# A change to a kernel

A Trainium2 kernel in raw Bass. Each change is traced through the code before it is run; then its result is given, and at the end why.

## The inputs

From the reference program:

~~~python
kernel_name = 'mk_conv_attn_hybrid_d4_conv_nhwc256_r4_5ef033'
~~~

The reference program's inputs, by name, type and shape:

~~~text
x: float32 [2, 16, 16, 64]
L0_conv_W_lk: float32 [64, 64]
L0_conv_W_rk: float32 [64, 64]
L0_conv_W_lv: float32 [64, 64]
L0_conv_W_rv: float32 [64, 64]
L0_conv_W_out: float32 [64, 64]
L0_conv_ln_agg_g: float32 [64]
L0_conv_ln_agg_b: float32 [64]
L0_conv_W1: float32 [64, 128]
L0_conv_b1: float32 [128]
L0_conv_W2: float32 [128, 64]
L0_conv_b2: float32 [64]
L0_conv_ln2_g: float32 [64]
L0_conv_ln2_b: float32 [64]
L1_conv_Wq: float32 [64, 64]
L1_conv_q_bias: float32 [64]
L1_conv_Wk: float32 [64, 64]
L1_conv_Wv: float32 [64, 64]
L1_conv_v_bias: float32 [64]
L1_conv_Wo: float32 [64, 64]
L1_conv_bo: float32 [64]
L2_attn_Wq: float32 [64, 512]
L2_attn_Wk: float32 [64, 512]
L2_attn_Wv: float32 [64, 512]
L2_attn_Wu: float32 [512, 64]
L2_attn_bu: float32 [64]
L2_ffn_Wr: float32 [64, 8]
L2_ffn_br: float32 [8]
L2_ffn_ln_g: float32 [8, 64]
L2_ffn_ln_b: float32 [8, 64]
L2_ffn_W1: float32 [8, 64, 256]
L2_ffn_b1: float32 [8, 256]
L2_ffn_W2: float32 [8, 256, 64]
L2_ffn_b2: float32 [8, 64]
L3_attn_norm_w: float32 [6, 64]
L3_attn_in_proj_w: float32 [6, 64, 256]
L3_attn_conv_w: float32 [6, 128, 4]
L3_attn_conv_b: float32 [6, 128]
L3_attn_x_proj_w: float32 [6, 128, 48]
L3_attn_dt_proj_w: float32 [6, 16, 128]
L3_attn_dt_proj_b: float32 [6, 128]
L3_attn_A_log: float32 [6, 128, 16]
L3_attn_D: float32 [6, 128]
L3_attn_out_proj_w: float32 [6, 128, 64]
L3_attn_norm_f_w: float32 [64]
L3_ffn_Wr: float32 [64, 8]
L3_ffn_br: float32 [8]
L3_ffn_W1: float32 [8, 64, 128]
L3_ffn_b1: float32 [8, 128]
L3_ffn_W2: float32 [8, 128, 64]
L3_ffn_b2: float32 [8, 64]
L3_ffn_gamma: float32 [64]
L3_ffn_beta: float32 [64]
~~~

## The kernel

This version passes the check below. Parts that the changes do not touch are left out, as marked.

~~~python
from contextlib import ExitStack
import numpy as np
import concourse.bass as bass
from concourse import mybir
F32 = mybir.dt.float32
BF16 = mybir.dt.bfloat16
ALU = mybir.AluOpType
ACT = mybir.ActivationFunctionType
AX = mybir.AxisListType
P = 128
B, GRID, D = 2, 16, 64
N = GRID * GRID
HALF = N // P
NG = HALF * B
H8 = 8
NE = 8
HID2 = 256
NL, DI, DS, RANK = 6, 128, 16, 16
SG = 4
NSG = DS // SG
UNITS = NL * B
EPS = 1e-5
CAPACITY = 80.0
CLAMP = 40.0
# ... lines 25 to 28 left out
def quadratics():
    roots = LOG1P.roots()
    upper = sorted((r for r in roots if r.imag > 0), key=lambda r: r.real)
    k2 = float(LOG1P.coef[-1]) ** (1.0 / len(upper))
    k = k2 ** 0.5
    return [(k, -k * r.real, k2 * r.imag ** 2) for r in upper]
class Columns:
    def __init__(self, blocks):
        self.at, self.size = {}, 0
        for name, n in blocks:
            self.at[name] = (self.size, n)
            self.size += n
    def of(self, tensor, name, rows=P):
        a, n = self.at[name]
        return tensor[0:rows, a:a + n]
CONST = Columns([("ident", P), ("heads", P), ("pairs", P), ("rope", 4 * N),
# ... lines 45 to 50 left out
WM = Columns([("inu", P), ("cw", 2 * P), ("inz", P), ("xp", 112), ("dtw", P), ("out", D),
              ("alog", DS), ("cb", 1), ("dtb", 1), ("d", 1), ("norm", 1)])
ROWS = Columns([(n, D) for n in ("agg_g", "agg_b", "b2", "ln2_g", "ln2_b", "vb", "bo", "bu", "normf",
                                 "gamma", "beta")] + [("br2", NE), ("br3", NE)])
def hybrid(nc, x, const, w0, w1, w2, w3, w5, wm, rows, out):
    ctx = ExitStack()
    with ctx:
        def sb(name, shape, dt=F32):
            return ctx.enter_context(nc.sbuf_tensor(name, shape, dt))
        sems = {}
        def sem(name):
            if name not in sems:
                sems[name] = ctx.enter_context(nc.semaphore(name))
            return sems[name]
# ... lines 65 to 69 left out
        X = sb("X", [P, HALF, B, D])
        Y = sb("Y", [P, HALF, B, D])
        Z = sb("Z", [P, HALF, B, D])
# ... lines 73 to 82 left out
        PS = ctx.enter_context(nc.psum_tensor("PS", [P, 8, 512], F32))
# ... lines 84 to 86 left out
        def row(name):
            n = ROWS.at[name][1]
            return ROWS.of(rowt, name).unsqueeze(1).to_broadcast([P, NG, n])
        def groups(tm):
            return tm[:].rearrange("p a b c -> p (a b) c")
        Xg, Yg, Zg = groups(X), groups(Y), groups(Z)
        def half_tm(tm, a):
            return tm[:, a].rearrange("p b c -> p (b c)")
# ... lines 95 to 134 left out
        uc, gz, dt, dtu, yg = (two(n, [P, N]) for n in ("uc", "gz", "dt", "dtu", "yg"))
        sp_u, sp_m = two("sp_u", [P, N]), two("sp_m", [P, N])
        ht = two("ht", [P, N + 4])
        hs2 = two("hs2", [P, HALF, P])
        xds, stack = two("xds", [P, N]), two("stack", [P, N], BF16)
        rest = sb("rest", [96, N])
        wcv, alog, amat = two("wcv", [P, 2 * P]), two("alog", [P, DS]), two("amat", [P, DS])
# ... lines 142 to 145 left out
        uz = PS[:, 6].rearrange("p (t n) -> p t n", t=2)
        xd, dtp = PS[0:112, 7, 0:N], PS[:, 7, N:2 * N]
        hidp, tr = PS[:, 7, 0:P].rearrange("p (a c) -> p a c", a=HALF), PS[:, 7, P:P + N]
        def layer_loaded(eng, i, s):
            eng.wait_ge(sem(f"ld_wm{(s // 2) % 2}"), i * 16 + 16 * (s // 4 + 1))
# ... lines 151 to 177 left out
        def _(pe):
            def to_T2(src, dst, ready, count, done):
                pe.wait_ge(sem(ready), count)
                for a in range(HALF):
                    last = pe.transpose(dst[:, a * P:(a + 1) * P], half_tm(src, a), ident)
                last.then_inc(sem(done), 1)
# ... lines 184 to 256 left out
            def r_scores(i):
                if i == 0:
                    pe.wait_ge(sem("r_rope"), 2)
                pe.wait_ge(sem("r_qm"), i + 1)
                for a in range(2):
                    last = pe.matmul(PS[:, i % 2, a * N:(a + 1) * N], qm[:, i, a * P:(a + 1) * P], roped[:, 1],
                                     start=True, stop=True)
                return last
            def r_values(i):
                b, h = divmod(i, H8)
                g, j = 2 * b + h // 4, 32 * (h % 4)
                if i == 0:
                    pe.wait_ge(sem("r_vs"), 3)
                for m in range(2):
                    last = pe.matmul(PS[j:j + 32, 4 + g // 2, (g % 2) * N:(g % 2 + 1) * N], vpad[:, m, b, h],
                                     probsT[:, i % 2, m], start=(m == 0), stop=(m == 1))
                return last
# ... lines 274 to 297 left out
            def a_scores(i):
                b, h = divmod(i, H8)
                c = h // 2
                if i == 0:
                    pe.wait_ge(sem("a_k"), 4)
                for a in range(2):
                    last = pe.matmul(PS[:, i % 2, a * N:(a + 1) * N], qz[:, c, h % 2, b, a * P:(a + 1) * P],
                                     kT[:, c, b], start=True, stop=True)
                return last
            def a_values(i):
                b, h = divmod(i, H8)
                c, j = h // 2, 64 * (h % 2)
                if i == 0:
                    pe.wait_ge(sem("a_vs"), NG)
                for m in range(2):
                    last = pe.matmul(PS[j:j + 64, 4 + c, b * N:(b + 1) * N], v2[:, m, b, h * D:(h + 1) * D],
                                     probsT[:, i % 2, m], start=(m == 0), stop=(m == 1))
                return last
# ... lines 316 to 328 left out
                last = pe.matmul(PS[:, 1, e:e + 1], w1raw[0:64, e * P:(e + 1) * P],
                                 W3.of(w3t, "b")[0:64, e // 2:e // 2 + 1], start=True, stop=True)
            last.then_inc(sem("x_b1"), 1)
            to_T2(Y, PS[:, 2, 0:N], "ln_norm", 4 * NG, "x_T")
            to_T2(Z, PS[:, 3, 0:N], "ln_norm", 5 * NG, "x_nT")
            pe.wait_ge(sem("x_Ts"), 1)
            for a in range(HALF):
                for b in range(B):
                    g = a * B + b
                    last = pe.matmul(PS[:, b, 32 + a * NE:32 + (a + 1) * NE], T2a[64 * b:64 * b + 64, a * P:(a + 1) * P],
                                     W3.of(w3t, "wr")[64 * b:64 * b + 64], start=True, stop=True)
            last.then_inc(sem("x_logit"), 1)
            pe.wait_ge(sem("x_nTs"), B)
            pe.wait_ge(sem("x_w1g"), NE)
            for e in range(2 * NE):
                if e >= 4:
                    pe.wait_ge(sem("x_gelu"), e - 3)
                pe.matmul(PS[:, 4 + e % 4], w1g[:, e * P:(e + 1) * P], both, start=True, stop=True)\
                    .then_inc(sem("x_h"), 1)
            pe.wait_ge(sem("x_shift"), 1)
            w2x = W3.of(w3t, "w2").rearrange("p (e c) -> p e c", e=2 * NE)
            for pair in range(4):
                for r in range(2):
                    for ch in range(2):
                        e = (2 * pair + r) * 2 + ch
                        pe.wait_ge(sem("x_gelu"), e + 1)
                        last = pe.matmul(PS[64 * r:64 * r + 64, pair], w2x[:, e],
                                         hid[:, e].rearrange("p b n -> p (b n)"), start=(ch == 0), stop=(ch == 1))
                last.then_inc(sem("x_y"), 1)
            pe.wait_ge(sem("x_w"), 1)
            for g in range(NG):
                a, b = divmod(g, B)
                last = pe.transpose(PS[0:NE, 4, b * N + a * P:b * N + (a + 1) * P], rt(64 + g * NE, NE), ident)
            last.then_inc(sem("x_wT"), 1)
            pe.wait_ge(sem("x_wTs"), 1)
            selE = CONST.of(cst, "experts", NE).rearrange("p (t n) -> p t n", t=4)
            for pair in range(4):
                bank = 5 + pair % 2
                if pair >= 2:
                    pe.wait_ge(sem("x_wide"), pair - 1)
                pe.matmul(PS[:, bank], selE[:, pair], wT, start=True, stop=True).then_inc(sem("x_wbc"), 1)
            pe.wait_ge(sem("x_yw"), 4)
            for g in range(NG):
                a, b = divmod(g, B)
                cols = slice(b * N + a * P, b * N + (a + 1) * P)
                pe.matmul(PS[:, 7, g * D:(g + 1) * D], wT[:, cols], W3.of(w3t, "b2", NE), start=True, stop=False)
                for pair in range(4):
                    last = pe.matmul(PS[:, 7, g * D:(g + 1) * D], yT[:, pair, cols], CONST.of(cst, "fold"),
                                     start=False, stop=(pair == 3))
            last.then_inc(sem("x_out"), 1)
            def prep_transpose(u, k, b):
                pe.wait_ge(sem("m_hs"), u + 1)
                for a in range(HALF):
                    last = pe.transpose(tr[:, a * P:(a + 1) * P], hs2[b][:, a], ident)
                last.then_inc(sem("m_tr"), 1)
            def prep_in(u, k, b, layers):
                pe.wait_ge(sem("m_ht"), u * 2 + 2)
                pe.wait_ge(sem("m_wc"), layers)
                pe.matmul(uz[:, 0], wcv[k][:, 0:P], ht[b][:, 3:3 + N], start=True, stop=False)
                pe.matmul(uz[:, 0], wcv[k][:, P:2 * P], ht[b][:, 1:1 + N], start=False, stop=True)
                pe.matmul(uz[:, 1], WM.of(wmt[k], "inz", 64), ht[b][0:64, 3:3 + N], start=True, stop=True)\
                    .then_inc(sem("m_uz"), 1)
            def prep_x(u, k, b):
                pe.wait_ge(sem("m_uc"), u + 1)
                pe.matmul(xd, WM.of(wmt[k], "xp"), uc[b][:], start=True, stop=True).then_inc(sem("m_xd"), 1)
            def prep_dt(u, k, b):
                pe.wait_ge(sem("m_hi"), u + 1)
                pe.matmul(dtp, WM.of(wmt[k], "dtw")[96:112], xds[b][96:112], start=True, stop=True).then_inc(sem("m_dtp"), 1)
            def spread_b(u, b, g):
                if g is not None:
                    if g == 0:
                        pe.wait_ge(sem("m_stack"), u + 1)
                    for c in range(SG // 2):
                        for s in range(2):
                            last = pe.matmul(PS[:, c, s * N:(s + 1) * N],
                                             pick_b[0:96, SG * g + 2 * c + s:SG * g + 2 * c + s + 1]
                                             .to_broadcast([96, P]), stack[b][0:96], start=True, stop=True)
                    last.then_inc(sem("m_B"), 1)
            def spread_c(u, b, g):
                for c in range(SG // 2):
                    for s in range(2):
                        col = DS + SG * g + 2 * c + s
                        last = pe.matmul(PS[:, 2 + c, s * N:(s + 1) * N],
                                         pick_b[0:96, col:col + 1].to_broadcast([96, P]), stack[b][0:96],
                                         start=True, stop=True)
                last.then_inc(sem("m_C"), 1)
            def sum_y(u, b, g):
                pe.wait_ge(sem("m_hc"), u * NSG + g + 1)
                for s in range(SG):
                    last = pe.matmul(yps[b], ident, hc[g % 2][:, s],
                                     start=(g == 0 and s == 0), stop=(g == NSG - 1 and s == SG - 1))
                last.then_inc(sem("m_y"), 1)
            def out_proj(u, k, b):
                pe.wait_ge(sem("m_gate"), u + 1)
                for a in range(HALF):
                    last = pe.matmul(hidp[:, a], yg[b][:, a * P:(a + 1) * P], WM.of(wmt[k], "out"),
                                     start=True, stop=True)
                last.then_inc(sem("m_hid"), 1)
            def pe_step(i, s, first=False, last=False):
                u = i * 4 + s
                k, b = (s // 2) % 2, s % 2
                nk, nb = ((s + 1) // 2) % 2, (s + 1) % 2
                pk = ((s - 1) // 2) % 2
                for g in range(NSG):
                    if g > 0:
                        pe.wait_ge(sem("m_dbu"), u * NSG + g)
                    elif not first:
                        pe.wait_ge(sem("m_dbu"), u * NSG)
                    spread_b(u, b, g)
                    if g == 0:
                        if not first:
                            pe.wait_ge(sem("m_hc"), u * NSG)
                    else:
                        pe.wait_ge(sem("m_hc"), u * NSG + g)
                    spread_c(u, b, g)
                    if g > 0:
                        sum_y(u, b, g - 1)
                    elif not first:
                        sum_y(u + -1, nb, NSG - 1)
                    if g == 0 and not first:
                        out_proj(u + -1, pk, nb)
                    if not last:
                        if g == 1:
                            prep_transpose(u + 1, nk, nb)
                            prep_in(u + 1, nk, nb, i * 2 + (s + 1) // 2 + 1)
                        if g == 3:
                            prep_x(u + 1, nk, nb)
                            prep_dt(u + 1, nk, nb)
            prep_transpose(0, 0, 0)
            prep_in(0, 0, 0, 1)
            prep_x(0, 0, 0)
            prep_dt(0, 0, 0)
            pe_step(0, 0, first=True)
            with pe.Fori(0, 2) as i:
                for s in range(1, 5):
                    pe_step(i, s)
            for s in range(9, 12):
                pe_step(0, s, last=(s == 11))
            sum_y(UNITS - 1, 1, NSG - 1)
            out_proj(UNITS - 1, 1, 1)
            to_T2(Y, PS[:, 0, 0:N], "ln_norm", 7 * NG, "y_T")
            pe.wait_ge(sem("y_mean"), 1)
            pe.wait_ge(sem("ld_w5"), 16)
            pe.matmul(PS[:, 1, 0:B * NE], small[:, 16:17].to_broadcast([P, P]), W5.of(w5t, "wr"),
                      start=True, stop=True).then_inc(sem("y_logit"), 1)
            pe.wait_ge(sem("y_Ts"), B)
            for e in range(NE):
                if e >= 4:
                    pe.wait_ge(sem("y_gelu"), e - 3)
                pe.matmul(PS[:, (2, 3, 6, 7)[e % 4]], W5.of(w5t, "w1")[:, e * P:(e + 1) * P], both,
                          start=True, stop=True).then_inc(sem("y_h"), 1)
            pe.wait_ge(sem("y_w2w"), 2)
            for b in range(B):
                for e in range(NE):
                    pe.wait_ge(sem("y_gelu"), e + 1)
                    last = pe.matmul(PS[64 * b:64 * b + 64, 4, 0:N], w2w[:, b, e], hid5[:, e, b],
                                     start=(e == 0), stop=(e == NE - 1))
            last.then_inc(sem("y_y"), 1)
            pe.wait_ge(sem("y_ys"), 1)
            pe.wait_ge(sem("y_b2w"), 1)
            for a in range(HALF):
                last = pe.matmul(PS[:, 5, a * P:(a + 1) * P], T2b[:, a * P:(a + 1) * P], ident,
                                 start=True, stop=False)
                last = pe.matmul(PS[:, 5, a * P:(a + 1) * P], y_ones, y_b2w, start=False, stop=True)
            last.then_inc(sem("y_out"), 1)
        @block.vector
        def _(v):
            def ln(j, src, dst, gain=None, shift=None):
                for g in range(NG):
                    v.bn_stats(stats[:, j, g], src[:, g]).then_inc(sem("ln_stats"), 1)
                for g in range(NG):
                    v.wait_ge(sem("ln_stats"), j * NG + g + 1)
                    v.bn_aggr(mv[:, j, g], stats[:, j, g]).then_inc(sem("ln_aggr"), 1)
                v.wait_ge(sem("ln_rstd"), j + 1)
                for g in range(NG):
                    v.tensor_scalar(dst[:, g], src[:, g], mv[:, j, g, 0:1], rstd[:, j, g:g + 1],
                                    ALU.subtract, ALU.mult).then_inc(sem("ln_norm"), 1)
                if gain is not None:
                    v.wait_ge(sem("ld_rows"), 16)
                    v.wait_ge(sem("ln_norm"), (j + 1) * NG)
                    v.tensor_tensor(dst, dst, row(gain), ALU.mult).then_inc(sem("ln_out"), 1)
                    v.wait_ge(sem("ln_out"), {0: 1, 1: 3, 7: 5}[j])
                    v.tensor_tensor(dst, dst, row(shift), ALU.add).then_inc(sem("ln_out"), 1)
            def apart(src, done):
                for b in range(B):
                    v.tensor_copy(T2d[64 * b:64 * b + 64, b], src[64 * b:64 * b + 64]).then_inc(sem(done), 1)
            steps = [0]
            def chain(ins):
                steps[0] += 1
                ins.then_inc(sem("v_chain"), 1)
                v.wait_ge(sem("v_chain"), steps[0])
            v.wait_ge(sem("e_xT"), 1)
            v.tensor_copy(T2a[:], PS[:, 0, 0:N]).then_inc(sem("e_xTs"), 1)
            v.wait_ge(sem("e_projs"), 1)
            def outer(dst, left, right, h):
                l = left.rearrange("p (x a) -> p a x", a=GRID)[:, :, 8 * h:8 * h + 8]
                r = right.rearrange("p (a y) -> p a y", a=GRID)
                return (edge(dst, h).rearrange("p a (x y) -> p a x y", y=GRID),
                        l.unsqueeze(3).to_broadcast([P, GRID, 8, GRID]),
                        r.unsqueeze(2).to_broadcast([P, GRID, 8, GRID]))
# ... lines 529 to 572 left out
            v.wait_ge(sem("ld_const"), 16)
            bias = ("qb", "qsb")
            for t in range(2):
                v.wait_ge(sem("r_proj"), t + 1)
                for s in range(2):
                    src = PS[:, t, s * N:(s + 1) * N]
                    if t == 0:
                        v.scalar_tensor_tensor(ropet[:, t, s], src, W1.of(w1t, bias[s]), rope[:, 2 * t + s],
                                               ALU.add, ALU.mult).then_inc(sem("r_half"), 1)
                    else:
                        v.tensor_tensor(ropet[:, t, s], src, rope[:, 2 * t + s], ALU.mult)\
                            .then_inc(sem("r_half"), 1)
# ... lines 585 to 642 left out
            def over(ap, n=NG):
                return ap.unsqueeze(2).to_broadcast([P, n, NE])
            def softmax_shift(dst, src, top, n):
                chain(v.tensor_reduce(top, per(src, n), AX.X, ALU.max))
                chain(v.tensor_tensor(per(dst, n), per(src, n), over(top, n), ALU.subtract))
            def top2(mask, p, n, gt, eq):
                sh = [P, n, NE, NE]
                mine = per(p, n).unsqueeze(3).to_broadcast(sh)
                other = per(p, n).unsqueeze(2).to_broadcast(sh)
                view = lambda t: t.rearrange("p (g e j) -> p g e j", g=n, e=NE)
                before = CONST.of(cst, "before").rearrange("p (e j) -> p e j", e=NE).unsqueeze(1).to_broadcast(sh)
                chain(v.tensor_tensor(view(gt), other, mine, ALU.is_gt))
                chain(v.tensor_tensor(view(eq), other, mine, ALU.is_equal))
                chain(v.tensor_tensor(view(eq), view(eq), before, ALU.mult))
                chain(v.tensor_tensor(gt, gt, eq, ALU.add))
                chain(v.tensor_reduce(mask, view(gt), AX.X, ALU.add))
                chain(v.tensor_scalar(mask, mask, 1.5, None, ALU.is_lt))
            lg, pr, wts, msk = rt(0, 32), rt(32, 32), rt(64, 32), rt(96, 32)
            sc4, gt2, eq2 = rt(128, 4), rt(160, 256), rt(416, 256)
            v.wait_ge(sem("x_logit"), 1)
            for b in range(B):
                chain(v.tensor_tensor(lg.rearrange("p (a b e) -> p a b e", a=HALF, b=B)[:, :, b],
                                      PS[:, b, 32:48].rearrange("p (a e) -> p a e", a=HALF),
                                      ROWS.of(rowt, "br2").unsqueeze(1).to_broadcast([P, HALF, NE]), ALU.add))
            softmax_shift(lg, lg, sc4, NG)
            v.sem_inc(sem("x_shift"), 1)
            v.wait_ge(sem("x_exp"), 1)
            chain(v.tensor_reduce(sc4, per(pr), AX.X, ALU.add))
            chain(v.reciprocal(sc4, sc4))
            chain(v.tensor_tensor(per(pr), per(pr), over(sc4), ALU.mult))
            top2(msk, pr, NG, gt2, eq2)
            chain(v.tensor_tensor(wts, msk, pr, ALU.mult))
            chain(v.tensor_reduce(sc4, per(wts), AX.X, ALU.add))
            chain(v.reciprocal(sc4, sc4))
            v.tensor_tensor(per(wts), per(wts), over(sc4), ALU.mult).then_inc(sem("x_w"), 1)
            v.wait_ge(sem("x_wT"), 1)
            v.tensor_copy(wT, PS[0:NE, 4]).then_inc(sem("x_wTs"), 1)
            wide = lambda n: big[:, 14336 + 512 * (n % 2):14336 + 512 * (n % 2 + 1)]
            for pair in range(4):
                v.wait_ge(sem("x_wide"), pair + 1)
                v.wait_ge(sem("x_y"), pair + 1)
                v.tensor_tensor(yT[:, pair], wide(pair), PS[:, pair], ALU.mult).then_inc(sem("x_yw"), 1)
            v.wait_ge(sem("x_out"), 1)
            chain(v.tensor_tensor(Xg, Xg, PS[:, 7, 0:NG * D].rearrange("p (g c) -> p g c", g=NG), ALU.add))
            ln(5, Xg, Yg)
            v.wait_ge(sem("ln_norm"), 6 * NG)
            def prep_clamp(u, k, b):
                v.wait_ge(sem("m_uz"), u + 1)
                v.tensor_scalar(xz[b][:, 0], uz[:, 0], WM.of(wmt[k], "cb"), -CLAMP, ALU.add, ALU.max)\
                    .then_inc(sem("m_x"), 1)
                v.tensor_scalar(xz[b][:, 1], uz[:, 1], -CLAMP, None, ALU.max).then_inc(sem("m_x"), 1)
            def gate(u, k, b):
                v.wait_ge(sem("m_y"), u * NSG + NSG)
                v.scalar_tensor_tensor(yg[b][:], uc[b][:], WM.of(wmt[k], "d"), yps[b],
                                       ALU.mult, ALU.add).then_inc(sem("m_yd"), 1)
                v.wait_ge(sem("m_yd"), u + 1)
                v.wait_ge(sem("m_gz"), u + 1)
                v.tensor_tensor(yg[b][:], yg[b][:], gz[b][:], ALU.mult).then_inc(sem("m_gate"), 1)
            def residual(u, b):
                v.wait_ge(sem("m_hid"), u + 1)
                v.tensor_tensor(Y[:, :, b], Y[:, :, b], hidp, ALU.add).then_inc(sem("m_res"), 1)
            def prep_dt(u, b):
                for q, (_, _, cq) in enumerate(quadratics()):
                    v.wait_ge(sem("m_q"), u * 4 + q + 1)
                    if q > 0:
                        v.wait_ge(sem("m_poly"), u * 4 + q)
                    src = sp_u[b][:] if q == 0 else dt[b][:]
                    v.scalar_tensor_tensor(dt[b][:], sp_q[b][:, q], cq, src, ALU.add, ALU.mult)\
                        .then_inc(sem("m_poly"), 1)
                v.wait_ge(sem("m_poly"), u * 4 + 4)
                v.wait_ge(sem("m_relu"), u + 1)
                v.tensor_tensor(dt[b][:], dt[b][:], sp_m[b][:], ALU.add).then_inc(sem("m_dt"), 1)
                v.wait_ge(sem("m_dt"), u + 1)
                v.wait_ge(sem("m_uc"), u + 1)
                v.tensor_tensor(dtu[b][:], dt[b][:], uc[b][:], ALU.mult).then_inc(sem("m_dtu"), 1)
            def v_step(i, s, first=False, last=False):
                u = i * 4 + s
                k, b = (s // 2) % 2, s % 2
                nk, nb = ((s + 1) // 2) % 2, (s + 1) % 2
                pk = ((s - 1) // 2) % 2
                prep_dt(u, b)
                for g in range(NSG):
                    v.wait_ge(sem("m_B"), u * NSG + g + 1)
                    if g == 0:
                        v.wait_ge(sem("m_dtu"), u + 1)
                    Bv = PS[:, 0:2].rearrange("p c (s n) -> p (c s) n", n=N)
                    Cv = PS[:, 2:4].rearrange("p c (s n) -> p (c s) n", n=N)
                    v.tensor_tensor(dbu[g % 2][:], dtu[b][:].unsqueeze(1).to_broadcast([P, SG, N]), Bv, ALU.mult)\
                        .then_inc(sem("m_dbu"), 1)
                    v.wait_ge(sem("m_dbu"), u * NSG + g + 1)
                    v.wait_ge(sem("m_da"), u * NSG + g + 1)
                    flat = lambda t: t.rearrange("p s n -> p (s n)")
                    v.tensor_tensor_scan(flat(hst[g % 2][:]), flat(da[b][:, SG * g:SG * g + SG]),
                                         flat(dbu[g % 2][:]), 0.0, ALU.mult, ALU.add).then_inc(sem("m_h"), 1)
                    if g == 0 and not first:
                        gate(u + -1, pk, nb)
                    v.wait_ge(sem("m_h"), u * NSG + g + 1)
                    v.wait_ge(sem("m_C"), u * NSG + g + 1)
                    v.tensor_tensor(hc[g % 2][:], hst[g % 2][:], Cv, ALU.mult).then_inc(sem("m_hc"), 1)
                    if g == 0 and not first:
                        residual(u + -1, nb)
                    if g == 2 and not last:
                        prep_clamp(u + 1, nk, nb)
            prep_clamp(0, 0, 0)
            v_step(0, 0, first=True)
            with v.Fori(0, 2) as i:
                for s in range(1, 5):
                    v_step(i, s)
            for s in range(9, 12):
                v_step(0, s, last=(s == 11))
            gate(UNITS - 1, 1, 1)
            residual(UNITS - 1, 1)
            v.wait_ge(sem("m_res"), UNITS)
            chain(v.tensor_tensor(Zg, Yg, Yg, ALU.mult))
            v.tensor_reduce(small[:, 0:4], Zg, AX.X, ALU.add).then_inc(sem("n_sum"), 1)
            v.wait_ge(sem("n_rstd"), 1)
            for g in range(NG):
                v.scalar_tensor_tensor(Zg[:, g], Yg[:, g], small[:, 8 + g:9 + g], ROWS.of(rowt, "normf"),
                                       ALU.mult, ALU.mult).then_inc(sem("n_out"), 1)
            v.wait_ge(sem("n_out"), NG)
            chain(v.tensor_tensor(Xg, Xg, Zg, ALU.add))
            ln(6, Xg, Yg)
            v.wait_ge(sem("y_T"), 1)
            chain(v.tensor_reduce(small[:, 15:16], PS[:, 0, 0:N], AX.X, ALU.add))
            v.tensor_scalar(small[:, 16:17], small[:, 15:16], 1.0 / N, None, ALU.mult).then_inc(sem("y_mean"), 1)
            apart(PS[:, 0, 0:N], "y_Ts")
            lg, pr, wts, msk = (small[:, 32 + 16 * t:48 + 16 * t] for t in range(4))
            sc2, gt2, eq2 = small[:, 96:98], small[:, 128:256], small[:, 256:384]
            load, br = small[:, 100:108], ROWS.of(rowt, "br3")
            v.wait_ge(sem("y_logit"), 1)
            chain(v.tensor_tensor(per(lg, B), per(PS[:, 1, 0:B * NE], B),
                                  br.unsqueeze(1).to_broadcast([P, B, NE]), ALU.add))
            softmax_shift(lg, lg, sc2, B)
            v.sem_inc(sem("y_shift"), 1)
            v.wait_ge(sem("y_exp"), 1)
            chain(v.tensor_reduce(sc2, per(pr, B), AX.X, ALU.add))
            chain(v.reciprocal(sc2, sc2))
            chain(v.tensor_tensor(per(pr, B), per(pr, B), over(sc2, B), ALU.mult))
            chain(v.tensor_tensor(load, pr[:, 0:NE], pr[:, NE:2 * NE], ALU.add))
            chain(v.tensor_scalar(load, load, N / CAPACITY, None, ALU.mult))
            chain(v.reciprocal(load, load))
            chain(v.tensor_scalar(load, load, 1.0, None, ALU.min))
            chain(v.tensor_tensor(per(lg, B), per(pr, B), load.unsqueeze(1).to_broadcast([P, B, NE]), ALU.mult))
            softmax_shift(lg, lg, sc2, B)
            v.sem_inc(sem("y_shift"), 1)
            v.wait_ge(sem("y_exp"), 2)
            chain(v.tensor_reduce(sc2, per(pr, B), AX.X, ALU.add))
            chain(v.reciprocal(sc2, sc2))
            chain(v.tensor_tensor(per(pr, B), per(pr, B), over(sc2, B), ALU.mult))
            top2(msk, pr, B, gt2, eq2)
            softmax_shift(lg, pr, sc2, B)
            v.sem_inc(sem("y_shift"), 1)
            v.wait_ge(sem("y_exp"), 3)
            chain(v.tensor_tensor(wts, wts, msk, ALU.mult))
            chain(v.tensor_reduce(sc2, per(wts, B), AX.X, ALU.add))
            chain(v.reciprocal(sc2, sc2))
            chain(v.tensor_tensor(per(wts, B), per(wts, B), over(sc2, B), ALU.mult))
            w2y = W5.of(w5t, "w2").rearrange("p (e c) -> p e c", e=NE)
            for b in range(B):
                v.tensor_tensor(w2w[:, b], w2y, wts[:, b * NE:(b + 1) * NE].unsqueeze(2).to_broadcast([P, NE, D]),
                                ALU.mult).then_inc(sem("y_w2w"), 1)
            chain(v.tensor_tensor(per(lg[0:NE], B), per(wts[0:NE], B),
                                  ident[0:NE, 0:NE].unsqueeze(1).to_broadcast([NE, B, NE]), ALU.mult))
            chain(v.tensor_reduce(sc2[0:NE], per(lg[0:NE], B), AX.X, ALU.add))
            chain(v.tensor_tensor(y_b2w.rearrange("p (b c) -> p b c", b=B),
                                  W5.of(w5t, "b2", NE).unsqueeze(1).to_broadcast([NE, B, D]),
                                  sc2[0:NE].unsqueeze(2).to_broadcast([NE, B, D]), ALU.mult))
            v.memset(y_ones, 1.0).then_inc(sem("y_b2w"), 1)
# ... lines 811 to 818 left out
        def _(act):
            act.preload_act_table_set("natural_log_exp_and_others")
            copy = lambda dst, src, **kw: act.activation(dst, src, ACT.Copy, **kw)
            def root(j):
                act.wait_ge(sem("ln_aggr"), (j + 1) * NG)
                act.activation(lnv[:, j], mv[:, j, :, 1], ACT.Ln, bias=eps_t[:]).then_inc(sem("ln_log"), 1)
                act.wait_ge(sem("ln_log"), j + 1)
                act.activation(rstd[:, j], lnv[:, j], ACT.Exp, scale=-0.5).then_inc(sem("ln_rstd"), 1)
# ... lines 827 to 836 left out
            act.wait_ge(sem("f0_h"), 1)
            act.activation(mlp_hid.rearrange("p b n -> p (b n)"), PS[:, 3], ACT.Relu, bias=W0.of(w0t, "b1"))\
                .then_inc(sem("f0_relu"), 1)
            root(1)
            act.wait_ge(sem("g_var"), 1)
            act.activation(small[:, 6:7], small[:, 5:6], ACT.Ln, bias=eps_t[:]).then_inc(sem("g_log"), 1)
            act.wait_ge(sem("g_log"), 1)
            act.activation(small[:, 7:8], small[:, 6:7], ACT.Exp, scale=-0.5).then_inc(sem("g_rstd"), 1)
            def attention(base):
                n = B * H8
                for i in range(n + 1):
                    if i < n:
# ... lines 849 to 851 left out
                        for a in range(2):
                            act.activation(probs[:, i % 2, a], PS[:, i % 2, a * N:(a + 1) * N], ACT.Exp,
                                           bias=rowmax[:, i, a:a + 1], accum_out=rowsum[:, i, a:a + 1])\
                                .then_inc(sem("h_exp"), 1)
                    if i >= 1:
                        act.wait_ge(sem("h_t"), base + i)
                        if i >= 3:
                            act.wait_ge(sem("h_av"), base + i - 2)
                        copy(probsT[:, (i - 1) % 2].rearrange("p a n -> p (a n)"), PS[:, 2 + (i - 1) % 2])\
                            .then_inc(sem("h_pT"), 1)
            attention(0)
            act.wait_ge(sem("h_av"), B * H8)
            copy(opad[:, 2:4].rearrange("p g n -> p (g n)"), PS[:, 5]).then_inc(sem("r_oT"), 1)
            root(2)
            for c in range(4):
                act.wait_ge(sem("a_proj"), c + 1)
                for j in range(2):
                    copy(qz[64 * j:64 * j + 64, c, j].rearrange("p b n -> p (b n)"), PS[64 * j:64 * j + 64, c],
                         scale=D ** -0.5).then_inc(sem("a_q"), 1)
            attention(B * H8)
            act.wait_ge(sem("h_av"), 2 * B * H8)
            for c in range(2, 4):
                copy(oT[:, c].rearrange("p b n -> p (b n)"), PS[:, 4 + c]).then_inc(sem("a_oT"), 1)
            root(3)
            root(4)
            act.wait_ge(sem("x_shift"), 1)
            act.activation(rt(32, 32), rt(0, 32), ACT.Exp).then_inc(sem("x_exp"), 1)
            act.wait_ge(sem("x_b1s"), 1)
            for e in range(2 * NE):
                act.wait_ge(sem("x_h"), e + 1)
                act.activation(hid[:, e].rearrange("p b n -> p (b n)"), PS[:, 4 + e % 4], ACT.Gelu,
                               bias=b1e[:, e:e + 1]).then_inc(sem("x_gelu"), 1)
            for pair in range(4):
                act.wait_ge(sem("x_wbc"), pair + 1)
                if pair >= 2:
                    act.wait_ge(sem("x_yw"), pair - 1)
                copy(big[:, 14336 + 512 * (pair % 2):14336 + 512 * (pair % 2 + 1)], PS[:, 5 + pair % 2])\
                    .then_inc(sem("x_wide"), 1)
            act.preload_act_table_set("natural_log_exp_and_others")
            root(5)
            def prep_norm(u, k, b, ready=None):
                if ready is None:
                    act.wait_ge(sem("m_res"), u + -1)
                else:
                    act.wait_ge(sem(ready[0]), ready[1])
                for a in range(HALF):
                    act.activation(sqs[:, a], Y[:, a, b], ACT.Square, accum_out=ssq[b][:, a:a + 1])\
                        .then_inc(sem("m_ssq"), 1)
                act.wait_ge(sem("m_ssq"), u * 2 + 2)
                act.activation(lrt[b][:], ssq[b][:], ACT.Ln, scale=1.0 / D, bias=eps_t[:]).then_inc(sem("m_log"), 1)
                act.wait_ge(sem("m_log"), u + 1)
                act.activation(rms[b][:], lrt[b][:], ACT.Exp, scale=-0.5).then_inc(sem("m_rms"), 1)
            def prep_ht(u, k, b):
                act.wait_ge(sem("m_tr"), u + 1)
                for c in range(2):
                    rows_ = slice(64 * c, 64 * c + 64)
                    act.activation(ht[b][rows_, 3 + c:3 + c + N], tr[rows_], ACT.Copy,
                                   scale=WM.of(wmt[k], "norm")[rows_]).then_inc(sem("m_ht"), 1)
            def prep_sig(u, k, b):
                for s in range(2):
                    act.wait_ge(sem("m_x"), u * 2 + s + 1)
                    act.activation(sg[b][:, s], xz[b][:, s], ACT.Exp, scale=-1.0).then_inc(sem("m_s1"), 1)
                    act.wait_ge(sem("m_s1"), u * 2 + s + 1)
                    act.activation(sg[b][:, s], sg[b][:, s], ACT.Ln, bias=1.0).then_inc(sem("m_s2"), 1)
                    act.wait_ge(sem("m_s2"), u * 2 + s + 1)
                    act.activation(sg[b][:, s], sg[b][:, s], ACT.Exp, scale=-1.0).then_inc(sem("m_sig"), 1)
            def prep_xd(u, k, b):
                act.wait_ge(sem("m_xd"), u + 1)
                act.activation(xds[b][0:112], xd, ACT.Copy).then_inc(sem("m_xds"), 1)
                act.activation(stack[b][0:96], xd[0:96], ACT.Copy).then_inc(sem("m_hi"), 1)
            def prep_softplus(u, k, b):
                act.wait_ge(sem("m_dtp"), u + 1)
                dtb = WM.of(wmt[k], "dtb")
                act.activation(sp_u[b][:], dtp, ACT.Abs, bias=dtb).then_inc(sem("m_abs"), 1)
                act.activation(sp_m[b][:], dtp, ACT.Relu, bias=dtb).then_inc(sem("m_relu"), 1)
                act.wait_ge(sem("m_abs"), u + 1)
                act.activation(sp_u[b][:], sp_u[b][:], ACT.Exp, scale=-1.0).then_inc(sem("m_u"), 1)
                act.wait_ge(sem("m_u"), u + 1)
                for q, (kq, bq, _) in enumerate(quadratics()):
                    act.activation(sp_q[b][:, q], sp_u[b][:], ACT.Square, scale=kq, bias=quad_t[:, q:q + 1])\
                        .then_inc(sem("m_q"), 1)
            def decay(u, k, b, layers):
                act.wait_ge(sem("m_dt"), u + 1)
                act.wait_ge(sem("m_a"), layers)
                for g in range(NSG):
                    for s in range(SG):
                        n = SG * g + s
                        last = act.activation(da[b][:, n, 1:N], dt[b][:, 1:N], ACT.Exp, scale=amat[k][:, n:n + 1])
                    last.then_inc(sem("m_da"), 1)
            def prep_weights(u, k, b):
                if b == 0:
                    act.activation(alog[k][:], WM.of(wmt[k], "alog"), ACT.Exp).then_inc(sem("m_alog"), 1)
            def a_step(i, s, first=False, last=False):
                u = i * 4 + s
                k, b = (s // 2) % 2, s % 2
                nk, nb = ((s + 1) // 2) % 2, (s + 1) % 2
                decay(u, k, b, i * 2 + s // 2 + 1)
                if not last:
                    if nb == 0:
                        layer_loaded(act, i, s + 1)
                    prep_weights(u + 1, nk, nb)
                    prep_norm(u + 1, nk, nb, ("ln_norm", 6 * NG) if first else None)
                    prep_ht(u + 1, nk, nb)
                    prep_sig(u + 1, nk, nb)
                    prep_xd(u + 1, nk, nb)
                    prep_softplus(u + 1, nk, nb)
            act.wait_ge(sem("ld_wm0"), 16)
            prep_weights(0, 0, 0)
            prep_norm(0, 0, 0, ("ln_norm", 6 * NG))
            prep_ht(0, 0, 0)
            prep_sig(0, 0, 0)
            prep_xd(0, 0, 0)
            prep_softplus(0, 0, 0)
            a_step(0, 0, first=True)
            with act.Fori(0, 2) as i:
                for s in range(1, 5):
                    a_step(i, s)
            for s in range(9, 12):
                a_step(0, s, last=(s == 11))
            act.wait_ge(sem("n_sum"), 1)
            act.activation(small[:, 4:8], small[:, 0:4], ACT.Ln, scale=1.0 / D, bias=eps_t[:])\
                .then_inc(sem("n_log"), 1)
            act.wait_ge(sem("n_log"), 1)
            act.activation(small[:, 8:12], small[:, 4:8], ACT.Exp, scale=-0.5).then_inc(sem("n_rstd"), 1)
            root(6)
            slg, spr, swt = small[:, 32:48], small[:, 48:64], small[:, 64:80]
            for n, dst in enumerate((spr, spr, swt)):
                act.wait_ge(sem("y_shift"), n + 1)
                act.activation(dst, slg, ACT.Exp).then_inc(sem("y_exp"), 1)
            for e in range(NE):
                act.wait_ge(sem("y_h"), e + 1)
                act.activation(hid5[:, e].rearrange("p b n -> p (b n)"), PS[:, (2, 3, 6, 7)[e % 4]], ACT.Gelu,
                               bias=W5.of(w5t, "b1")[:, e:e + 1]).then_inc(sem("y_gelu"), 1)
            act.preload_act_table_set("natural_log_exp_and_others")
            root(7)
        @block.gpsimd
        def _(pool):
            for q, (_, bq, _) in enumerate(quadratics()):
                pool.memset(quad_t[:, q:q + 1], bq).then_inc(sem("consts0"), 1)
            pool.memset(zero_t[:], 0.0).then_inc(sem("consts0"), 1)
            pool.memset(T2d[:], 0.0).then_inc(sem("consts0"), 1)
            pool.memset(eps_t[:], EPS).then_inc(sem("consts"), 1)
            for h in range(2):
                if h == 0:
                    pool.wait_ge(sem("e_projs"), 2)
                l = proj[:, 2].rearrange("p (x a) -> p a x", a=GRID)[:, :, 8 * h:8 * h + 8]
                r = proj[:, 3].rearrange("p (a y) -> p a y", a=GRID)
                pool.tensor_tensor(edge(lvrv, h).rearrange("p a (x y) -> p a x y", y=GRID),
# ... lines 1000 to 1017 left out
            def prep_weights(i, s, k):
                layer_loaded(pool, i, s)
                pool.tensor_tensor(wcv[k][:].rearrange("p (t n) -> p t n", t=2),
                                   WM.of(wmt[k], "inu").unsqueeze(1).to_broadcast([P, 2, P]),
                                   WM.of(wmt[k], "cw").rearrange("p (t n) -> p t n", t=2), ALU.mult)\
                    .then_inc(sem("m_wc"), 1)
                pool.wait_ge(sem("m_alog"), i * 2 + s // 2 + 1)
                pool.tensor_tensor(amat[k][:], zero_t[:].to_broadcast([P, DS]), alog[k][:], ALU.subtract)\
                    .then_inc(sem("m_a"), 1)
            def prep_scale(u, b):
                pool.wait_ge(sem("m_rms"), u + 1)
                sh = [P, HALF, 2, D]
                pool.tensor_tensor(hs2[b][:].rearrange("p a (c e) -> p a c e", c=2),
                                   Y[:, :, b].unsqueeze(2).to_broadcast(sh),
                                   rms[b][:].unsqueeze(2).unsqueeze(3).to_broadcast(sh), ALU.mult)\
                    .then_inc(sem("m_hs"), 1)
            def prep_uc(u, b):
                pool.wait_ge(sem("m_sig"), u * 2 + 1)
                pool.tensor_tensor(uc[b][:], xz[b][:, 0], sg[b][:, 0], ALU.mult).then_inc(sem("m_uc"), 1)
            def prep_gz(u, b):
                pool.wait_ge(sem("m_stack"), u + 1)
                pool.wait_ge(sem("m_sig"), u * 2 + 2)
                pool.tensor_tensor(gz[b][:], xz[b][:, 1], sg[b][:, 1], ALU.mult).then_inc(sem("m_gz"), 1)
            def prep_stack(u, b):
                pool.wait_ge(sem("m_hi"), u + 1)
                pool.wait_ge(sem("m_xds"), u + 1)
                pool.tensor_tensor(rest[:], xds[b][0:96], stack[b][0:96], ALU.subtract).then_inc(sem("m_split"), 1)
                pool.wait_ge(sem("m_split"), u * 3 + 1)
                pool.tensor_tensor(stack[b][32:64], rest[32:64], zero_t[32:64].to_broadcast([32, N]),
                                   ALU.add).then_inc(sem("m_split"), 1)
                pool.wait_ge(sem("m_split"), u * 3 + 2)
                pool.tensor_tensor(stack[b][64:96], rest[64:96], zero_t[64:96].to_broadcast([32, N]),
                                   ALU.add).then_inc(sem("m_split"), 1)
                pool.wait_ge(sem("m_split"), u * 3 + 3)
                pool.tensor_tensor(stack[b][64:96], rest[64:96], stack[b][64:96], ALU.subtract)\
                    .then_inc(sem("m_stack"), 1)
            def p_prep(i, s):
                u, k, b = i * 4 + s, (s // 2) % 2, s % 2
                if b == 0:
                    prep_weights(i, s, k)
                prep_scale(u, b)
                prep_uc(u, b)
                prep_stack(u, b)
                prep_gz(u, b)
# ... lines 1062 to 1091 left out
def twice(w):
    return np.concatenate([w, w], axis=0)
def diagonal(w):
    z = np.zeros_like(w)
    return np.concatenate([np.concatenate([w, z], 1), np.concatenate([z, w], 1)], 0)
def packed(columns, parts):
    out = np.zeros((P, columns.size), np.float32)
    for name, value in parts.items():
        value = np.asarray(value, np.float32)
        columns.of(out, name, value.shape[0])[:] = value
    return out
def laid_out(i):
# ... lines 1104 to 1128 left out
    for n in range(NL):
# ... lines 1130 to 1135 left out
        layers.append(packed(WM, {
            "inu": twice(m["in_proj_w"][n][:, :DI]), "cw": cw, "inz": m["in_proj_w"][n][:, DI:],
            "xp": np.concatenate([xp[:, RANK:]] * 3 + [xp[:, :RANK]], axis=1), "dtw": dtw,
            "out": m["out_proj_w"][n], "alog": m["A_log"][n], "cb": col(m["conv_b"][n]),
            "dtb": col(m["dt_proj_b"][n]), "d": col(m["D"][n]), "norm": twice(col(m["norm_w"][n]))}))
    rows = np.concatenate([np.asarray(i[n]).reshape(-1) for n in (
        "L0_conv_ln_agg_g", "L0_conv_ln_agg_b", "L0_conv_b2", "L0_conv_ln2_g", "L0_conv_ln2_b", "L1_conv_v_bias",
        "L1_conv_bo", "L2_attn_bu", "L3_attn_norm_f_w", "L3_ffn_gamma", "L3_ffn_beta", "L2_ffn_br",
        "L3_ffn_br")])
    return {"x": np.ascontiguousarray(i["x"]), "const": constants(), "w0": w0, "w1": w1, "w2": w2, "w3": w3,
            "w5": w5, "wm": np.stack(layers), "rows": rows}
def kernel(**inputs):
    import concourse.bacc as bacc
    from concourse.bass_utils import run_bass_kernel_spmd
    arrays = laid_out({n: np.asarray(v) for n, v in inputs.items()})
    nc = bacc.Bacc("TRN2", target_bir_lowering=False, num_devices=1)
    args = [nc.dram_tensor("in_" + n, a.shape, F32, kind="ExternalInput").ap() for n, a in arrays.items()]
    out = nc.dram_tensor("out", (B, GRID, GRID, D), F32, kind="ExternalOutput").ap()
    hybrid(nc, *args, out)
    r = run_bass_kernel_spmd(nc, [{"in_" + n: a for n, a in arrays.items()}], core_ids=[0])
    return r.results[0]["out"]
~~~

## The check

Each version is built for the chip and then run in the instruction-level simulator with its race detector on. The run must end, and the outputs must be finite and agree with the reference within bounds. A version can fail by a data race, a semaphore race, a deadlock, NaN or inf, wrong values, a read of memory that it has not written, or a refusal by the build. The simulator fills memory that was never written with NaN and refuses most reads of bytes that still belong to an earlier tile.

## Change 1, to the kernel above

~~~diff
--- before.py
+++ after.py
@@ -392,7 +392,7 @@
                 pe.wait_ge(sem("m_uc"), u + 1)
                 pe.matmul(xd, WM.of(wmt[k], "xp"), uc[b][:], start=True, stop=True).then_inc(sem("m_xd"), 1)
             def prep_dt(u, k, b):
-                pe.wait_ge(sem("m_hi"), u + 1)
+                pe.wait_ge(sem("m_xds"), u + 1)
                 pe.matmul(dtp, WM.of(wmt[k], "dtw")[96:112], xds[b][96:112], start=True, stop=True).then_inc(sem("m_dtp"), 1)
             def spread_b(u, b, g):
                 if g is not None:
@@ -430,30 +430,24 @@
                 nk, nb = ((s + 1) // 2) % 2, (s + 1) % 2
                 pk = ((s - 1) // 2) % 2
                 for g in range(NSG):
-                    if g > 0:
+                    if g == 0 and not first:
+                        sum_y(u + -1, nb, NSG - 1)
+                    if g > 0 or not first:
                         pe.wait_ge(sem("m_dbu"), u * NSG + g)
-                    elif not first:
-                        pe.wait_ge(sem("m_dbu"), u * NSG)
                     spread_b(u, b, g)
-                    if g == 0:
-                        if not first:
-                            pe.wait_ge(sem("m_hc"), u * NSG)
-                    else:
+                    if g == 0 and not first:
+                        out_proj(u + -1, pk, nb)
+                    if g > 0 or not first:
                         pe.wait_ge(sem("m_hc"), u * NSG + g)
                     spread_c(u, b, g)
+                    if g == 1 and not last:
+                        prep_transpose(u + 1, nk, nb)
+                        prep_in(u + 1, nk, nb, i * 2 + (s + 1) // 2 + 1)
                     if g > 0:
                         sum_y(u, b, g - 1)
-                    elif not first:
-                        sum_y(u + -1, nb, NSG - 1)
-                    if g == 0 and not first:
-                        out_proj(u + -1, pk, nb)
-                    if not last:
-                        if g == 1:
-                            prep_transpose(u + 1, nk, nb)
-                            prep_in(u + 1, nk, nb, i * 2 + (s + 1) // 2 + 1)
-                        if g == 3:
-                            prep_x(u + 1, nk, nb)
-                            prep_dt(u + 1, nk, nb)
+                    if g == 3 and not last:
+                        prep_x(u + 1, nk, nb)
+                        prep_dt(u + 1, nk, nb)
             prep_transpose(0, 0, 0)
             prep_in(0, 0, 0, 1)
             prep_x(0, 0, 0)
@@ -721,6 +715,8 @@
                 nk, nb = ((s + 1) // 2) % 2, (s + 1) % 2
                 pk = ((s - 1) // 2) % 2
                 prep_dt(u, b)
+                if not first:
+                    gate(u + -1, pk, nb)
                 for g in range(NSG):
                     v.wait_ge(sem("m_B"), u * NSG + g + 1)
                     if g == 0:
@@ -735,13 +731,11 @@
                     v.tensor_tensor_scan(flat(hst[g % 2][:]), flat(da[b][:, SG * g:SG * g + SG]),
                                          flat(dbu[g % 2][:]), 0.0, ALU.mult, ALU.add).then_inc(sem("m_h"), 1)
                     if g == 0 and not first:
-                        gate(u + -1, pk, nb)
+                        residual(u + -1, nb)
                     v.wait_ge(sem("m_h"), u * NSG + g + 1)
                     v.wait_ge(sem("m_C"), u * NSG + g + 1)
                     v.tensor_tensor(hc[g % 2][:], hst[g % 2][:], Cv, ALU.mult).then_inc(sem("m_hc"), 1)
-                    if g == 0 and not first:
-                        residual(u + -1, nb)
-                    if g == 2 and not last:
+                    if g == 1 and not last:
                         prep_clamp(u + 1, nk, nb)
             prep_clamp(0, 0, 0)
             v_step(0, 0, first=True)
@@ -918,18 +912,19 @@
             def prep_xd(u, k, b):
                 act.wait_ge(sem("m_xd"), u + 1)
                 act.activation(xds[b][0:112], xd, ACT.Copy).then_inc(sem("m_xds"), 1)
-                act.activation(stack[b][0:96], xd[0:96], ACT.Copy).then_inc(sem("m_hi"), 1)
+                act.wait_ge(sem("m_xds"), u + 1)
+                act.activation(stack[b][0:96], xds[b][0:96], ACT.Copy).then_inc(sem("m_hi"), 1)
             def prep_softplus(u, k, b):
                 act.wait_ge(sem("m_dtp"), u + 1)
                 dtb = WM.of(wmt[k], "dtb")
                 act.activation(sp_u[b][:], dtp, ACT.Abs, bias=dtb).then_inc(sem("m_abs"), 1)
-                act.activation(sp_m[b][:], dtp, ACT.Relu, bias=dtb).then_inc(sem("m_relu"), 1)
                 act.wait_ge(sem("m_abs"), u + 1)
                 act.activation(sp_u[b][:], sp_u[b][:], ACT.Exp, scale=-1.0).then_inc(sem("m_u"), 1)
                 act.wait_ge(sem("m_u"), u + 1)
                 for q, (kq, bq, _) in enumerate(quadratics()):
                     act.activation(sp_q[b][:, q], sp_u[b][:], ACT.Square, scale=kq, bias=quad_t[:, q:q + 1])\
                         .then_inc(sem("m_q"), 1)
+                act.activation(sp_m[b][:], dtp, ACT.Relu, bias=dtb).then_inc(sem("m_relu"), 1)
             def decay(u, k, b, layers):
                 act.wait_ge(sem("m_dt"), u + 1)
                 act.wait_ge(sem("m_a"), layers)
~~~

### Trace

1. The hunks, in diff order.
- PE `prep_dt`: the wait moves from `m_hi` to `m_xds`; it touches `xds[b][96:112]` and `dtp` in bank 7.
- `pe_step`: `sum_y(u-1, nb, 3)` moves ahead of the first `spread_b`; `out_proj(u-1)` moves between `spread_b` and `spread_c`; `prep_transpose`/`prep_in` move ahead of `sum_y(u,b,0)`. The g=3 order stays. Banks 0-3, 6, 7 and `yps`.
- `v_step`: `gate(u-1)` moves to directly after `prep_dt(u,b)`; `residual(u-1)` moves ahead of the `m_h` wait at g=0; `prep_clamp(u+1)` moves from g=2 to g=1.
- ACT `prep_xd`: `stack` is copied from `xds`, behind a new `m_xds` wait.
- ACT `prep_softplus`: the `Relu` on `dtp` becomes the last instruction.

2. `m_xds` in PE `prep_dt`. Both `xd` (bank 7, columns 0:256) and `dtp` (256:512) share a bank, and the Trainium skill's page on PSUM says two engines on one bank and quadrant collide even at disjoint columns. Can PE write `dtp` while ACT still reads `xd`? The one remaining ACT read is `act.activation(xds[b][0:112], xd, ACT.Copy).then_inc(sem("m_xds"), 1)`. The second copy now reads SBUF. The wait for `u+1` therefore covers the last PSUM read and also the write of rows 96:112.

3. The new ACT read of `xds[b][0:96]`. The same engine wrote it one instruction earlier; `act.wait_ge(sem("m_xds"), u + 1)` stands between. Unit 0 gives 1 and the wait is 1; unit 11 gives 12 and the wait is 12. The source is the fp32 copy, so the BF16 rounding has the same input. Pool waits for `m_hi` and `m_xds` before `rest`. The old `stack[b]` is read by `spread_c` of u-2 in PE order before the `prep_x` of u that releases ACT.

4. `Relu` last. Vector waits for `m_relu` at `u+1` before it adds `sp_m`, so no data is missed. ACT needs nothing from vector between the squares and the Relu. Does the longer read of bank 7 meet a PE write? After `prep_dt(u)` at g=3 of step u-1, PE runs `sum_y`, `spread_b` (banks 0 and 1), then `out_proj(u-1)`, which writes `hidp` in bank 7. It waits for `m_gate` at u. Vector reaches that gate only after `prep_dt(u,b)`, whose text has `v.wait_ge(sem("m_relu"), u + 1)`. So `m_gate` = u implies the Relu of unit u has finished. For the first step there is no `out_proj`; the next bank 7 write is `prep_transpose(1)` at g=1, after `m_dbu` ≥ 1, which follows `m_dtu` and so the Relu. This depends on `gate` standing after `prep_dt`, and it does.

5. Cycle check at g=0, u=1. PE `sum_y(0,0,3)` waits `m_hc` ≥ 4, reached in vector step 0. It raises `m_y` to 4. Vector: `prep_dt(1)` needs `m_q` and `m_relu` from ACT, which need `m_dtp` = 2, issued at PE g=3 of step 0. Then `gate(0)` needs `m_y` ≥ 4 and `m_gz` ≥ 1, both free of later work. PE: `m_dbu` ≥ 4 is met, `spread_b` needs `m_stack` ≥ 2, then `out_proj(0)` needs `m_gate` ≥ 1. Vector: `m_B` ≥ 5, scan, `residual(0)` needs `m_hid` ≥ 1, which PE gives before `spread_c`. PE then gives `m_C` = 5. No cycle. At u=11 the numbers are `m_hc` 44, `m_gate` 11, `m_hid` 11: same shape.

6. Cycle check at g=1. PE does `spread_b`, `spread_c`, then waits `m_hs` ≥ u+2. The chain is pool `prep_scale(u+1)`, `m_rms`, ACT `prep_norm(u+1)`, `m_res` ≥ u, given by `residual(u-1)` at vector g=0. Vector at g=1 already has `m_B` and `m_C` and then waits in `prep_clamp(u+1)` for `m_uz` ≥ u+2. PE `prep_in` needs `m_ht` from ACT and `m_wc` from pool; neither waits for vector g=2. ACT's decay waits only for `m_dt` and `m_a`. The layer load that ACT and pool await is issued in left-out lines; the vector and PE events for any earlier layer in the same `wmt[k]` have all occurred by then. PE then finds `m_hc` ≥ 4u+1 for `sum_y(u,b,0)`. No cycle.

7. Bank 7 around `residual` and `tr`. Vector reads `hidp` (0:128), PE later writes `tr` (128:384) in the same bank. The `m_hs` wait passes only through `m_res` ≥ u, hence after that read. Next, `prep_x` writes `xd` over `tr`; PE's `m_ht` wait in `prep_in` already covers both ACT reads.

8. `uz`, bank 6. `prep_in(u+1)` writes after PE has waited `m_hc` ≥ 4u+1, and `prep_clamp(u)` lies earlier in vector order; for u=0 it precedes `v_step(0)`. Its completion is tied as well: `m_x` feeds `m_sig`, `m_uc`, `m_xd` and the rest of that unit's preparation.

9. `hc` double buffer, since `sum_y(u,b,0)` moved down. Vector writes `hc[0]` again at g=2 behind `m_C` ≥ 4u+3. PE's `spread_c` for g=2 follows `sum_y` for g=0, and the Trainium skill's tensor engine page states matmuls complete in program order. For g=1 of u, `hc[1]` was read by `sum_y(u-1,3)`, now even earlier. At g=0, `hc[0]` was read by `sum_y(u-1,2)` in the prior PE step.

10. `yps`: its banks are in left-out lines. `gate(u-1)` reads it after `m_y`, and PE cannot reach `sum_y(u,b,0)` before `out_proj` waits `m_gate`, behind `m_yd`. So even a shared bank has no overlap, and the group of u-1 has closed before `start` of u.

11. Earlier `prep_clamp(u+1)` writes `xz[nb]`, last read by pool for unit u-1. `gate(u-1)` waited `m_gz` ≥ u; `prep_uc(u-1)` finished through `m_uc`; ACT's reads are before `m_sig`. Afterwards pool rewrites `uc[nb]` and `gz[nb]`, read by `gate(u-1)`; `residual` waited `m_hid`, which needs `m_gate`, so both gate reads are complete.

12. `yg[nb]` is rewritten by `gate(u-1)` after `m_hid` of unit u-3 was waited. `hst` reuse at g is covered: PE waited `m_hc` for the earlier chunk before the matching `m_B`. The in-place step in `gate` keeps its `m_yd` wait. The expression `u * NSG + g` at g=0 equals the old value. No new operand breaks an engine's memory rule.

13. Weighing. No printed line leaves an access open. The riskiest new situation is the late `Relu` read of bank 7 against the early `out_proj` write; vector's `m_relu` wait ahead of `gate` closes it. The remainder of risk is in the left-out load waits and `yps` placement. The forecast is a pass.

Verdict before the run: it passes the check (chance of passing: 90 in 100).

### Result

The version passed the check.

## Why change 1 passed

A near version failed with a data race:

~~~text
PsumBankConflict: PSUM bank conflict (core 0): PE WRITE(PS) and the earlier Activation READ(PS) both use PSUM bank 7, partitions 0-31, and nothing orders them: the earlier instruction is Activation instruction #162 and engine PE is only synchronized with Activation instructions through #161.
Prior Instruction I-3013 : ACT Activation out=[dt.bfloat16@stack0_set:[[256, 96], [1, 256]]] in=[dt.float32@PS_set+3584:[[4096, 96], [1, 256]], 0, 1, 0] func=ActivationFunctionType.Copy  update:S[m_hi]++1
[cut]
~~~

From that version to this one:

~~~diff
--- before.py
+++ after.py
@@ -913,5 +913,6 @@
                 act.wait_ge(sem("m_xd"), u + 1)
                 act.activation(xds[b][0:112], xd, ACT.Copy).then_inc(sem("m_xds"), 1)
-                act.activation(stack[b][0:96], xd[0:96], ACT.Copy).then_inc(sem("m_hi"), 1)
+                act.wait_ge(sem("m_xds"), u + 1)
+                act.activation(stack[b][0:96], xds[b][0:96], ACT.Copy).then_inc(sem("m_hi"), 1)
             def prep_softplus(u, k, b):
                 act.wait_ge(sem("m_dtp"), u + 1)
~~~

The easiest place to break was the earlier PE start in `prep_dt`. PE now waits on `m_xds` and then writes `dtp`, columns 256 to 511 of bank 7, beside `xd` in columns 0 to 255. The deciding rule, from the message and the Trainium skill's page on PSUM, is that two engines must be ordered per bank and quadrant, even on disjoint columns.

The near version had the same early wait, but its second copy still read `xd[0:96]` from PSUM and raised only `m_hi`. The message names that read: an Activation Copy into `stack0` with 96 partitions, source offset 3584 (7 × 512), updating `m_hi`, Activation #162. PE was ordered only through #161, which fits the copy that raises `m_xds`. The PE write's own line is cut; it is likely the `dtp` matmul.

Here the second copy is `act.activation(stack[b][0:96], xds[b][0:96], ACT.Copy)`. The `m_xds` increment thus marks the last ACT read of `xd`. The added `act.wait_ge(sem("m_xds"), u + 1)` orders ACT's read of SBUF it has just written. The kernel before the change read `xd` twice, but there PE waited on `m_hi`, after both reads.

The late `Relu` read of `dtp` is ordered by vector's `m_relu` wait ahead of `gate`, then `m_gate` before `out_proj`.

The trace in hindsight. The forecast was right. Step 2 decided it: the single remaining ACT read of `xd` carries `m_xds`, which is exactly what the near version lacked. Step 3 closed the new SBUF read, and step 4 the moved `Relu`. Step 6 rested on left-out lines for the layer loads, and step 10 on the unseen banks of `yps`, though its argument covers a shared bank; the pass shows that in the simulator neither one deadlocked or raced. It settles nothing about the chip, where this version is not run.

To carry over. When a wait on PSUM readers is moved to an earlier semaphore, list every instruction that still reads that bank, including other columns, and check that the new semaphore is raised by the last of them or after it.
